# A change to a kernel

A Trainium2 kernel in raw Bass. Each change is traced through the code before it is run; then its result is given, and at the end why.

## The inputs

From the reference program:

~~~python
kernel_name = 'mk_gnn_resnorm_d4_gnn_r32_3bca52'
~~~

The reference program's inputs, by name, type and shape:

~~~text
x: float32 [3125, 128]
src: int32 [100000]
dst: int32 [100000]
edge_attr_16: float32 [100000, 16]
edge_attr_32: float32 [100000, 32]
edge_type_9: int32 [100000]
L0_gnn_Wl1: float32 [128, 128]
L0_gnn_bl1: float32 [128]
L0_gnn_Wr1: float32 [128, 128]
L0_gnn_Wl2: float32 [128, 128]
L0_gnn_bl2: float32 [128]
L0_gnn_Wr2: float32 [128, 128]
L1_gnn_W_msg: float32 [128, 128]
L1_gnn_b_msg: float32 [128]
L1_gnn_edge_embed: float32 [9, 128]
L1_gnn_W_ih: float32 [384, 128]
L1_gnn_W_hh: float32 [384, 128]
L1_gnn_b_ih: float32 [384]
L1_gnn_b_hh: float32 [384]
L2_gnn_vn_emb: float32 [1, 128]
L2_gnn_conv_edge_w: float32 [3, 16, 128]
L2_gnn_conv_edge_b: float32 [3, 128]
L2_gnn_conv_w1: float32 [3, 128, 256]
L2_gnn_conv_b1: float32 [3, 256]
L2_gnn_conv_w2: float32 [3, 256, 128]
L2_gnn_conv_b2: float32 [3, 128]
L2_gnn_bn_gamma: float32 [3, 128]
L2_gnn_bn_beta: float32 [3, 128]
L2_gnn_vn_w1: float32 [2, 128, 256]
L2_gnn_vn_b1: float32 [2, 256]
L2_gnn_vn_g1: float32 [2, 256]
L2_gnn_vn_be1: float32 [2, 256]
L2_gnn_vn_w2: float32 [2, 256, 128]
L2_gnn_vn_b2: float32 [2, 128]
L2_gnn_vn_g2: float32 [2, 128]
L2_gnn_vn_be2: float32 [2, 128]
L3_gnn_Wl0: float32 [128, 128]
L3_gnn_bl0: float32 [128]
L3_gnn_Wr0: float32 [128, 128]
L3_gnn_br0: float32 [128]
L3_gnn_We0: float32 [32, 128]
L3_gnn_att0: float32 [4, 32]
L3_gnn_b0: float32 [128]
L3_gnn_g0: float32 [128]
L3_gnn_be0: float32 [128]
L3_gnn_Wl1: float32 [128, 128]
L3_gnn_bl1: float32 [128]
L3_gnn_Wr1: float32 [128, 128]
L3_gnn_br1: float32 [128]
L3_gnn_We1: float32 [32, 128]
L3_gnn_att1: float32 [4, 32]
L3_gnn_b1: float32 [128]
L3_gnn_g1: float32 [128]
L3_gnn_be1: float32 [128]
L3_gnn_Wl2: float32 [128, 128]
L3_gnn_bl2: float32 [128]
L3_gnn_Wr2: float32 [128, 128]
L3_gnn_br2: float32 [128]
L3_gnn_We2: float32 [32, 128]
L3_gnn_att2: float32 [1, 128]
L3_gnn_b2: float32 [128]
L3_gnn_g2: float32 [128]
L3_gnn_be2: float32 [128]
~~~

## The kernel

This version passes the check below. Parts that the changes do not touch are left out, as marked.

~~~python
import concourse.bass as bass
from concourse import mybir
from contextlib import ExitStack
F32, I32 = mybir.dt.float32, mybir.dt.int32
ALU, ACT, AX = mybir.AluOpType, mybir.ActivationFunctionType, mybir.AxisListType
P = 128
D = 128
N, E = 3125, 100000
TILES = -(-N // P)
NP = TILES * P
CH = 4
GE = CH * P
# ... lines 13 to 19 left out
NSP = STEPS + 12
BF16, F16 = mybir.dt.bfloat16, mybir.dt.float16
TYPES = 9
# ... lines 23 to 26 left out
COLS = [(a, min(512, NP - a)) for a in range(0, NP, 512)]
DVE_SHARE, ACT_SHARE = 72, 96
AHEAD = 7
HALF = NP // 2
COUNTED = NP + TYPES + 1
BLOCKS = [range(4 * b, min(4 * b + 4, TILES)) for b in range(-(-TILES // 4))]
BANKS = len(BLOCKS)
# ... lines 34 to 39 left out
def stages():
    whole = lambda *names: [(*n, False) for n in names]
    pieces = lambda *names: [(*n, True) for n in names]
    def norm(name):
        return pieces(("dve", f"{name} norm stats"), ("act", f"{name} norm root"), ("dve", f"{name} norm out"))
    yield from whole(("pool", "constants"), ("dve", "step tables 1"), ("pe", "sum of tile ends"),
# ... lines 46 to 51 stand in the diff
        yield from pieces(("pe", f"sage {l} neighbours"), ("dve", f"sage {l} mean"), ("pe", f"sage {l} self"),
                          ("dve", f"sage {l} add"), ("act", f"sage {l} relu"))
        if l == 2:
            yield from norm("sage")
        yield from pieces(("pe", f"sage {l} transpose"), ("act", f"sage {l} transposed"))
    yield from whole(("dve", "gru edges"))
    yield from pieces(("pe", "gru messages"), ("act", "gru messages out"), ("pe", "gru r"), ("act", "gru r gate"),
# ... lines 59 to 61 left out
    yield from norm("gru")
    yield from pieces(("pe", "gru transpose"), ("act", "gru transposed"))
    for l in range(3):
        yield from pieces(("pe", f"gin {l} rows"), ("act", f"gin {l} rows out"))
        yield from whole(("dve", f"gin {l} edges"))
        if l < 2:
            yield from whole(("pe", f"gin {l} virtual up"), ("act", f"gin {l} virtual up out"),
                             ("pe", f"gin {l} virtual down"), ("act", f"gin {l} virtual down out"),
                             ("dve", f"gin {l} virtual node"))
        yield from pieces(("dve", f"gin {l} add"), ("pe", f"gin {l} up 0"), ("act", f"gin {l} up 0 out"),
                          ("pe", f"gin {l} up 1"), ("act", f"gin {l} up 1 out"), ("pe", f"gin {l} down"),
                          ("act", f"gin {l} down out"), ("dve", f"gin {l} residual"))
    yield from pieces(("pe", "gin transpose"))
    yield from norm("gin")
    for l in range(3):
        yield from pieces(("pe", f"gat {l} transpose"), ("act", f"gat {l} transposed"), ("pe", f"gat {l} left"),
# ... lines 78 to 81 left out
        yield from whole(("dve", f"gat {l} edges"))
        yield from norm(f"gat {l}")
    yield from pieces(("dve", "gat 2 affine"), ("act", "gat 2 relu"))
    yield from norm("last")
ORDER = list(stages())
ENGINE = {name: engine for engine, name, _ in ORDER}
TURNS = {name: sum(not s[2] for s in ORDER[:k]) for k, (_, name, _) in enumerate(ORDER)}
PIECES = {name: sum(s[2] for s in ORDER[:k]) for k, (_, name, _) in enumerate(ORDER)}
def build(nc, a, out):
    ctx = ExitStack()
    with ctx:
        def sb(name, shape, dt=F32):
            return ctx.enter_context(nc.sbuf_tensor(name, shape, dt))
        def sem(name):
            return ctx.enter_context(nc.semaphore(name))
        res = sb("res", [P, NP])
        ht = sb("ht", [P, NP])
        agg = sb("agg", [P, NSP * 16])
        hr = sb("hr", [P, NP])
        w1 = sb("w1", [P, NP])
        w2 = sb("w2", [P, NP])
# ... lines 103 to 105 left out
        cnt = xr[0:TYPES + 1, :]
        rdeg = sb("rdeg", [P, TILES])
# ... lines 108 to 113 left out
        ident = sb("ident", [P, P])
        iota_d = sb("iota_d", [P, P])
        iota_t = sb("iota_t", [P, TYPES])
# ... lines 117 to 119 left out
        selcnt = sb("selcnt", [TYPES + 1, 1])
        ends, endi, past_g = hr[:, 2000:2000 + GROUPS], hr[0:TILES - 1, 2200:2200 + GROUPS].bitcast(I32), \
            hr[:, 2400:2400 + GROUPS]
        past, gstep = hr[:, 2600:2600 + NSP], hr[:, 2900:2900 + NSP]
        gl = sb("gl", [P, 1])
        steps_to_end = sb("steps_to_end", [TILES - 1, 1], I32)
        type_counts = sb("type_counts", [P, TILES * (TYPES + 1)])
        node_ids = xr[:, NP:NP + HALF].bitcast(F16)
# ... lines 128 to 134 left out
        dloc = sb("dloc", [P, NSP * CH])
# ... lines 136 to 142 left out
        rows_i = hr[0:CROWS, 0:RW].bitcast(I32)
        rows_f = w2[0:CROWS, 0:RW]
        pen = w2[0:CROWS, RW:2 * RW]
        arena = sb("rows_and_onehots", [P, 2 * RING * CH * D])
        Gall = arena[:, 0:RING * CH * D]
        G = [Gall[:, i * CH * D:(i + 1) * CH * D] for i in range(RING)]
        OH = [arena[:, (RING + i) * CH * P:(RING + i + 1) * CH * P] for i in range(RING)]
        TOHB = [sb(f"TOHB{i}", [P, CH, TYPES + 1], BF16) for i in range(2)]
# ... lines 151 to 160 stand in the diff
        ea4 = [hr[:, i * P:(i + 1) * P] for i in range(RING)]
        WT = [hr[:, RING * P + i * CH * 132:RING * P + (i + 1) * CH * 132] for i in range(2)]
        spare = [w[:, k * 512:(k + 1) * 512] for w in (w1, w2) for k in range(6)]
        rows = spare[0:RING]
        OHT, msg, lk = spare[0:RING], spare[RING:RING + 2], spare[RING + 2:RING + 4]
        far = hr[:, 2080:2080 + CH * P]
        OHTB = ([hr[:, 2592 + i * 256:2592 + (i + 1) * 256].bitcast(BF16) for i in range(2)]
# ... lines 168 to 197 left out
        for k in VEC_ROWS:
            n = a[k].shape[1]
            W[k] = sb("r_" + k, [P, n])
            loads.append((W[k][:, :], a[k].to_broadcast([P, n])))
        ps = ctx.enter_context(nc.psum_tensor("ps", [P, 4096], F32))
        def bank(i, n=512, p=P):
            return ps[0:p, 512 * i:512 * i + n]
        table = nc.dram_tensor("node_table", (NP, D), F32, kind="Internal").ap()
        adjacency = nc.dram_tensor("adjacency", (TILES * P, NP), F32, kind="Internal").ap()
        adjacency_t = nc.dram_tensor("adjacency_turned", (TILES * P, NP), F32, kind="Internal").ap()
# ... lines 208 to 210 left out
        turn = sem("turn")
        piece = [sem(f"piece{p}") for p in range(len(COLS))]
        loaded = sem("loaded")
        lists_in = sem("lists_in")
        stored = sem("stored")
        dlink = sem("dlink")
        alink = sem("alink")
        plink = sem("plink")
        fcopy = sem("fcopy")
        n_loads, n_lists = len(loads) + 1, 6
        gathered = [sem(f"gathered{q}") for q in range(RING)]
        edge_rows_in = [sem(f"edge_rows{q}") for q in range(RING)]
# ... lines 223 to 230 stand in the diff
        onehots_stored = [sem(f"onehots_stored{i}") for i in range(2)]
# ... lines 232 to 238 stand in the diff
            d["gathered"], d["gathered before"] = gathered, list(before["gathered"])
            used = [-(-(GROUPS - q) // RING) for q in range(RING)]
            d["landed"], d["passes before"] = groups_landed, len(EDGES)
            before["gathered"] = [b + 16 * CH * k for b, k in zip(before["gathered"], used)]
            d["listed"], d["listed before"] = lists_made, before["listed"]
            before["listed"] += GROUPS // 2 + 1
# ... lines 245 to 259 left out
        def begin(eng, name):
            if TURNS[name]:
                eng.wait_ge(turn, TURNS[name])
            if PIECES[name]:
                for p in range(len(COLS)):
                    eng.wait_ge(piece[p], PIECES[name])
        def by_piece(eng, name):
            assert (name, True) in [s[1:] for s in ORDER]
            eng.wait_ge(turn, TURNS[name])
            for p, (c, w) in enumerate(COLS):
                if PIECES[name]:
                    eng.wait_ge(piece[p], PIECES[name])
                yield p, slice(c, c + w), range(c // P, (c + w) // P)
# ... lines 273 to 277 left out
        def held(eng, semaphore, value):
            if not (isinstance(value, int) and value < 1):
                eng.wait_ge(semaphore, value)
# ... lines 281 to 294 left out
        def columns_of(b):
            return slice(BLOCKS[b][0] * P, (BLOCKS[b][-1] + 1) * P)
        @block.sync
        def _(sp):
            sp.dma_start(src_g[:, 0:CHUNKS], a["src_cols"]).then_inc(lists_in, 16)
            sp.dma_start(endi[:, :], a["dst_ends"].to_broadcast([TILES - 1, GROUPS])).then_inc(lists_in, 16)
# ... lines 301 to 303 left out
            sp.dma_start(res[:, :].rearrange("p (t f) -> p t f", f=D),
# ... lines 305 to 313 left out
            def store_turned(s, u):
                row = s * P if isinstance(s, int) else sp.snap(s * P)
                held(sp, onehots_copied, s + 1)
                for to, staged in ((onehots32, turned32), (onehots16, turned16)):
                    sp.dma_start(to[bass.ds(row, P), :], staged[u % 2]).then_inc(onehots_stored[u % 2], 16)
            def edge_rows(S, l_at, depth, parts, then=None):
                sp.wait_ge(stored, IN_TABLE[l_at])
                def load(s, u):
                    g = sp.value_load(group_i[0:1, bass.ds(s, 1)], min_val=0, max_val=GROUPS - 1)
                    held(sp, S["projected"], s - depth + 1)
                    if "scanned" in S:
                        held(sp, S["scanned"], s - depth + 1)
# ... lines 326 to 330 left out
                with sp.Fori(1, NSG // RING) as j:
                    for u in range(RING):
                        load(j * RING + u, u)
            sp.wait_ge(turn, TURNS["step order"] + 1)
            pen_dst = pen_rows.rearrange("(p k h c) e -> h p k (c e)", k=2, h=4, c=CH)
            for h in range(4):
# ... lines 337 to 357 stand in the diff
                    i = k * TILES + t
                    held(sp, summed_up, TILES + i - len(ADJ) + 1 if i >= len(ADJ) else 0)
                    sp.dma_start(ADJ[i % len(ADJ)], adjacency_t[t * P:(t + 1) * P, :]).then_inc(counts_in[i % len(ADJ)], 16)
            for l in range(3):
                store(f"gin {l} rows out", hr, table)
                def gin_parts(g, u, s, l=l):
                    sp.dma_start(ea1[u % 4][0:64, :], a["ea16"][bass.ds(g * 64, 64), :]).then_inc(GIN[l]["edge_data"][u], 16)
# ... lines 365 to 374 left out
            for l in range(3):
                store(f"gat {l} left out", hr, table)
                H = HEADS[l]
                begin(sp, f"gat {l} edges")
# ... lines 379 to 381 left out
                def gat_parts(g, u, s, l=l, H=H):
                    sp.dma_start(ea4[u][:, :], a["ea32"][bass.ds(g * P, P), :]).then_inc(GAT[l]["edge_data"][u], 16)
                    sp.dma_start(pn[u][0:CH * H, :],
                                 pen_rows[bass.ds(g * 16, CH * H), :]).then_inc(GAT[l]["edge_data"][u], 16)
                    for of, to in ((onehots16, OHTB[u % 4]), (onehots32, OHT[u])):
                        sp.dma_start(to, of[bass.ds(s * P, P), :]).then_inc(GAT[l]["edge_data"][u], 16)
                edge_rows(GAT[l], f"gat {l} edges", 4, gat_parts)
            for p, (c, w) in enumerate(COLS):
                sp.wait_ge(piece[p], PIECES["last norm out"] + 1)
                if c + w <= N:
                    sp.dma_start(out[c:c + w].rearrange("(t p) f -> p t f", p=P),
                                 res[:, c:c + w].rearrange("p (t f) -> p t f", f=D)).then_inc(stored, 16)
                else:
                    assert w == P
                    sp.dma_start(out[c:N], res[0:N - c, c:c + w]).then_inc(stored, 16)
            sp.wait_ge(stored, IN_TABLE["gat 2 edges"] + 16 * len(COLS))
        @block.gpsimd
        def _(pool):
            n = 0
            def link(ins):
                nonlocal n
                n += 1
                ins.then_inc(plink, 1)
                pool.wait_ge(plink, n)
            for m in (ident, ones, selcnt):
# ... lines 407 to 416 left out
            link(pool.affine_select(out=ident[:, :], in_=ident[:, :], compare_op=ALU.not_equal, fill=1.0, base=0,
                                    pattern=[[-1, P]], channel_multiplier=1))
            link(pool.affine_select(out=selcnt[:, :], in_=selcnt[:, :], compare_op=ALU.not_equal, fill=1.0, base=-TYPES,
                                    pattern=[[0, 1]], channel_multiplier=1))
            exact = dict(allow_small_or_imprecise_dtypes=True)
            pool.iota(iota_d[:, :], [[1, P]], base=0, channel_multiplier=0, **exact)
            pool.iota(iota_t[:, :], [[1, TYPES]], base=0, channel_multiplier=0, **exact)
            pool.iota(iota_s[:, :], [[1, NSP]], base=0, channel_multiplier=0, **exact)
            pool.iota(node_ids, [[1, NP]], base=-HALF, channel_multiplier=0, **exact)
            pool.iota(pcol[:, 0:1], [[0, 1]], base=0, channel_multiplier=1, **exact)
            pool.iota(pcol[:, 1:2], [[0, 1]], base=P, channel_multiplier=P, **exact).then_inc(turn, 1)
            def order_fields(s):
                g = pool.value_load(group_i[0:1, bass.ds(s, 1)], min_val=0, max_val=GROUPS - 1)
                pool.tensor_copy(fields[:, bass.ds(s * 16, 16)], packed[:, bass.ds(g * 16, 16)]).then_inc(fcopy, 1)
            pool.wait_ge(turn, TURNS["step order"])
# ... lines 432 to 443 stand in the diff
                    pool.tensor_copy(idx8[slot][:, :], src_g[:, bass.ds(k * 2 * CH, 2 * CH)]).then_inc(S["listed"], 1)
                def fetch_rows(slot, part, S=S):
                    for i in range(part * CH, (part + 1) * CH):
                        q = (2 * slot + part) % RING
                        pool.indirect_dma_start(
                            out=G[q][:, (i % CH) * D:(i % CH + 1) * D], out_offset=None, in_=table[:, :],
                            in_offset=bass.IndirectOffsetOnAxis(ap=idx8[slot][:, i:i + 1], axis=0),
# ... lines 451 to 457 left out
                def fetch_groups(k, slot, S=S, list_rows=list_rows, fetch_rows=fetch_rows, announce=announce):
                    if not (isinstance(k, int) and k < RING // 2):
                        done = pool.value_load(taken_i[0:1, bass.ds(k * 2 + (1 - RING), 1)], min_val=1, max_val=STEPS)
# ... lines 461 to 479 left out
        def _(act):
            n = 0
            def stage(name):
                assert ENGINE[name] == "act"
                begin(act, name)
# ... lines 485 to 491 left out
            def out_of_psum(name, dst, func=ACT.Copy, **more):
                for p, cs, _ in pieces(name):
                    if func == ACT.Copy:
                        act.copy(dst[:, cs], ps[:, cs]).then_inc(piece[p], 1)
                    else:
                        act.activation(dst[:, cs], ps[:, cs], func, **more).then_inc(piece[p], 1)
            def order_fields(s):
                g = act.value_load(group_i[0:1, bass.ds(s, 1)], min_val=0, max_val=GROUPS - 1)
                act.copy(fields[:, bass.ds(s * 16, 16)], packed[:, bass.ds(g * 16, 16)]).then_inc(fcopy, 1)
            act.wait_ge(turn, TURNS["step order"])
            with act.Fori(0, ACT_SHARE // 8) as j:
                for k in range(8):
                    order_fields(j * 8 + (DVE_SHARE + k))
            begin(act, "adjacency")
            act.sem_inc(bank_copied, PARTS)
            for t in range(TILES):
# ... lines 508 to 514 stand in the diff
                    act.wait_ge(bank_counted, steps * PARTS + (b + 1))
                    act.copy(totals[t % 2][:, cs], counted).then_inc(bank_copied, 1)
            out_of_psum("x transposed", ht)
            begin(act, "type counts out")
            for c, w in COLS:
                m = act.copy(cnt[:, c:c + w], ps[0:TYPES + 1, c:c + w])
# ... lines 521 to 535 stand in the diff
                    root_of("sage norm root")
                out_of_psum(f"sage {l} transposed", ht)
            out_of_psum("gru messages out", w2)
            out_of_psum("gru r gate", w1, ACT.Sigmoid, bias=gbias[:, 0:1])
            for p, cs, _ in pieces("gru n"):
                act.activation(w1[:, cs], w1[:, cs], ACT.Tanh, bias=W["col_L1_gnn_b_ih"][:, 2:3]).then_inc(piece[p], 1)
            out_of_psum("gru z gate", w2, ACT.Sigmoid, bias=gbias[:, 1:2])
            root_of("gru norm root")
            out_of_psum("gru transposed", ht, ACT.Identity, bias=vn[:, 0:1])
            for l in range(3):
                out_of_psum(f"gin {l} rows out", hr)
                S = GIN[l]
                begin(act, f"gin {l} edges")
# ... lines 549 to 551 left out
                def copy_turned(s, u):
                    act.wait_ge(onehots_turned, s + 1)
                    held(act, onehots_stored[u % 2], (s - u % 2) * 16)
                    act.copy(turned32[u % 2], bank(4 + u % 2))
                    act.copy(turned16[u % 2], bank(4 + u % 2)).then_inc(onehots_copied, 1)
# ... lines 557 to 566 left out
                if l < 2:
                    stage(f"gin {l} virtual up out")
                    for k in range(2):
                        v = act.activation(vm[:, k:k + 1], ps[:, 512 * k:512 * k + 1], ACT.Relu,
                                           scale=vs1[:, 2 * l + k:2 * l + k + 1], bias=vb1[:, 2 * l + k:2 * l + k + 1])
                    v.then_inc(turn, 1)
                    stage(f"gin {l} virtual down out")
                    act.activation(vt[:, :], ps[:, 0:1], ACT.Relu, scale=vs2[:, l:l + 1],
                                   bias=vb2[:, l:l + 1]).then_inc(turn, 1)
                for k in range(2):
                    out_of_psum(f"gin {l} up {k} out", w2 if k == 0 else hr, ACT.Relu,
# ... lines 578 to 581 left out
            for l in range(3):
# ... lines 583 to 590 left out
                for k in range(3):
                    for p, cs, ts in pieces(f"gat {l} right part {k}"):
                        act.copy(right_parts[:, k, ts.start:ts.stop],
                                 w1[:, cs].rearrange("p (t f) -> p t f", f=D)).then_inc(piece[p], 1)
                begin(act, f"gat {l} edges")
                act.wait_ge(stored, IN_TABLE[f"gat {l} edges"])
                def body(s, u, S=S, H=H, C=C, KH=CH * H):
                    if on(s):
# ... lines 599 to 604 left out
                        act.activation(bank(0, KH), fall[:, 0:KH], ACT.Exp, scale=-1.0)
                        act.activation(wt[:, :, C], fall[:, 0:KH], ACT.Exp, scale=-1.0).then_inc(S["weight"], 1)
                    if on(s + 2):
                        act.wait_ge(S["seg_max"], s + 3)
                        act.copy(segout[u % 2][:, 0:CH * (H + 1)], bank(5, CH * (H + 1))).then_inc(S["seg_out"], 1)
                    held(act, S["onehot"], s + AHEAD)
                    for c in range(CH):
                        act.activation(far[:, c * P:(c + 1) * P], iota_d[:, :], ACT.Abs, scale=-1.0,
                                       bias=dloc[:, bass.ds((s + AHEAD) * CH + c, 1)]).then_inc(S["far"], 1)
                    act.wait_ge(S["far"], (s + AHEAD + 1) * CH)
                    held(act, S["scattered"], s)
# ... lines 616 to 623 left out
        def _(pe):
            def stage(name):
                assert ENGINE[name] == "pe"
                begin(pe, name)
# ... lines 628 to 630 left out
            def transpose_all(name, x):
                for p, _, ts in pieces(name):
                    for t in ts:
                        m = pe.transpose(ps[:, t * P:(t + 1) * P], x[:, t * P:(t + 1) * P], ident[:, :])
                    m.then_inc(piece[p], 1)
            def rows_of(name, xt, w):
                for p, _, ts in pieces(name):
                    for t in ts:
                        m = pe.matmul(ps[:, t * P:(t + 1) * P], xt[:, t * P:(t + 1) * P], w, start=True, stop=True)
                    m.then_inc(piece[p], 1)
            def features_of(name, *terms):
                for p, cs, _ in pieces(name):
                    for k, (w, x) in enumerate(terms):
                        m = pe.matmul(ps[:, cs], w, x[:, cs], start=(k == 0), stop=(k == len(terms) - 1))
                    m.then_inc(piece[p], 1)
            def scatter(s, u, S):
                if not (isinstance(s, int) and s < 2):
                    pe.wait_ge(S["added"], s - 1)
                for c in range(CH):
                    m = pe.matmul(bank(u % 2, P), rows[u][:, c * D:(c + 1) * D], OH[u][:, c * P:(c + 1) * P],
                                  start=(c == 0), stop=(c == CH - 1))
                return m
            stage("sum of tile ends")
            pe.matmul(bank(1, GROUPS, 1), ones[0:TILES - 1, 0:1], past_g[0:TILES - 1, :], start=True, stop=True)
            pe.matmul(bank(0, NSP), ones[0:TILES - 1, :], past[0:TILES - 1, :], start=True, stop=True).then_inc(turn, 1)
            begin(pe, "adjacency")
            def count_edges(s, u):
                t = pe.value_load(tile_i[0:1, bass.ds(s, 1)], min_val=0, max_val=TILES - 1)
                pe.wait_ge(edge_onehots, s + 1)
                for b in range(PARTS):
                    pe.wait_ge(bank_copied, t * PARTS + (b + 1))
                    for c in range(CH):
                        to = ps[:, columns_of(b)] if b < BANKS else bank(BANKS, TYPES + 1)
                        of = SOH[u % 2][c][:, columns_of(b)] if b < BANKS else TOHB[u % 2][:, c, :]
                        m = pe.matmul(to, TARGETS[u % 2][:, c * P:(c + 1) * P], of,
                                      start=(isinstance(s, int) and s == 0 and c == 0), stop=(c == CH - 1),
                                      skip_group_check=True)
                    m.then_inc(bank_counted, 1)
            pe.sem_inc(bank_counted, PARTS)
            walk(pe, count_edges, rounds=2)
# ... lines 671 to 689 stand in the diff
                    m = pe.matmul(to, x[:, j * P:(j + 1) * P], adj[:, j * P:(j + 1) * P],
                                  start=(j == 0), stop=(j == TILES - 1))
                m.then_inc(summed_up, 1)
            turn_tile(0)
            for t in range(TILES):
                if t + 1 < TILES:
# ... lines 696 to 702 stand in the diff
                    i = SUMS.index(name) * TILES + t
                    pe.wait_ge(counts_in[i % len(ADJ)], 16 * (i // len(ADJ) + 1) + FIRST_IN[i % len(ADJ)])
                    pe.wait_ge(sums_out, TILES + i - 3)
                    sum_tile(bank(i % 4, P), x, ADJ[i % len(ADJ)])
            for l in (1, 2):
                if l == 2:
                    sum_rows("sage 2 edges", hr)
                rows_of(f"sage {l} neighbours", agg, W[f"L0_gnn_Wl{l}"][:, :])
                rows_of(f"sage {l} self", ht, W[f"L0_gnn_Wr{l}"][:, :])
                transpose_all(f"sage {l} transpose", hr if l == 1 else res)
            sum_rows("gru edges", res)
            Wih, Whh = ([W[f"L1_gnn_W_{v}h"][:, k * D:(k + 1) * D] for k in range(3)] for v in "ih")
            features_of("gru messages", (W["L1_gnn_W_msg"][:, :], agg), (W["L1_aug"][:, :], cnt))
            features_of("gru r", (Wih[0], w2), (Whh[0], ht))
            features_of("gru hn", (Whh[2], ht))
            features_of("gru in", (Wih[2], w2))
            features_of("gru z", (Wih[1], w2), (Whh[1], ht))
            transpose_all("gru state rows", hr)
            transpose_all("gru transpose", res)
            for l in range(3):
                transpose_all(f"gin {l} rows", ht)
                S = GIN[l]
                begin(pe, f"gin {l} edges")
                def project(s, u, S=S, l=l):
# ... lines 727 to 729 left out
                    pe.matmul(bank(2 + u % 2), ea1[u % 4][:, :], W["L2_conv_edge"][:, l * CH * D:(l + 1) * CH * D],
                              start=True, stop=True).then_inc(S["projected"], 1)
                project(0, 0)
                def body(s, u, S=S, project=project, turns=l == 0):
# ... lines 734 to 737 left out
                    if turns:
                        held(pe, onehots_copied, s - 1)
                        for c in range(CH):
                            m = pe.transpose(bank(4 + u % 2)[:, c * P:(c + 1) * P], OH[u][:, c * P:(c + 1) * P], ident[:, :])
                        m.then_inc(onehots_turned, 1)
                walk(pe, body, rounds=13)
                if l < 2:
                    stage(f"gin {l} virtual up")
                    for k in range(2):
                        m = pe.matmul(ps[:, 512 * k:512 * k + 1], W["L2_gnn_vn_w1"][:, (2 * l + k) * D:(2 * l + k + 1) * D],
                                      vsum[:, :], start=True, stop=True)
                    m.then_inc(turn, 1)
                    stage(f"gin {l} virtual down")
                    for k in range(2):
                        m = pe.matmul(ps[:, 0:1], W["L2_gnn_vn_w2"][:, (2 * l + k) * D:(2 * l + k + 1) * D],
                                      vm[:, k:k + 1], start=(k == 0), stop=(k == 1))
                    m.then_inc(turn, 1)
# ... lines 755 to 758 left out
                features_of(f"gin {l} down", (down[0], w2), (down[1], hr))
            transpose_all("gin transpose", w1)
            for l in range(3):
# ... lines 762 to 765 left out
                transpose_all(f"gat {l} transpose", res if l == 0 else w1)
                rows_of(f"gat {l} left", ht, W[f"L3_gnn_Wl{l}"][:, :])
                rows_of(f"gat {l} right", ht, W[f"L3_gnn_Wr{l}"][:, :])
                begin(pe, f"gat {l} edges")
                term = [bank(1), bank(2)]
                score_t, scan_back, seg_max = bank(3, P, KH), bank(4, KH + CH), bank(5, CH * (H + 1))
                max_of_edge, sums = bank(6, KH), bank(7, H * (C + 1))
                def project(s, u, S=S, l=l):
                    t = pe.value_load(tile_i[0:1, bass.ds(s, 1)], min_val=0, max_val=TILES - 1)
                    right = [xrb[:, bass.ds(t * (3 * D) + k * D, D)] for k in range(3)]
                    pe.wait_ge(S["edge_data"][u], rows_landed(s, u, S))
                    held(pe, S["attended"], s - 1)
# ... lines 778 to 783 left out
                def sum_weighted(s, u, S=S, H=H, C=C):
                    pe.wait_ge(S["weighted"], s + 1)
                    held(pe, S["added"], s)
# ... lines 787 to 791 left out
                def body(s, u, S=S, H=H, C=C, KH=KH, project=project, sum_weighted=sum_weighted):
# ... lines 793 to 800 left out
                    if on(s + 2):
                        pe.wait_ge(S["scanned"], s + 3)
                        pe.matmul(scan_back, scanned[0:KH + CH, :], ident[0:KH + CH, 0:KH + CH], start=True,
# ... lines 804 to 815 left out
                    if on(s + 3):
                        pe.wait_ge(S["score"], s + 4)
                        pe.transpose(score_t, score[(u + 3) % 4][:, 0:KH], ident[:, :]).then_inc(S["score_t"], 1)
# ... lines 819 to 821 left out
        def _(dve):
            n = 0
            def link(ins):
                nonlocal n
                n += 1
                ins.then_inc(dlink, 1)
                dve.wait_ge(dlink, n)
            def stage(name):
                assert ENGINE[name] == "dve"
                begin(dve, name)
# ... lines 832 to 836 left out
            def per_row(name, n):
                return W[name][:, None, :].to_broadcast([P, n, D])
# ... lines 839 to 845 left out
            def norm_out(name, dst, x):
                for p, _, ts in pieces(name):
                    link(dve.reciprocal(rstd[:, ts.start:ts.stop], root[:, ts.start:ts.stop]))
                    for t in ts:
                        ins = dve.tensor_scalar(dst[:, t * D:(t + 1) * D], x[:, t * D:(t + 1) * D], st[:, t, 0:1],
                                                rstd[:, t:t + 1], ALU.subtract, ALU.mult)
                    ins.then_inc(piece[p], 1)
            targets = bank(7, P)
            def one_hot(s, u, S):
                dve.tensor_tensor(OH[u][:, :].rearrange("p (c d) -> p c d", d=P),
                                  dloc[:, bass.ds(s * CH, CH)][:, :, None].to_broadcast([P, CH, P]),
                                  targets[:, None, :].to_broadcast([P, CH, P]), ALU.is_equal).then_inc(S["onehot"], 1)
            def finish(S):
# ... lines 859 to 863 left out
                dve.sem_inc(turn, 1)
            stage("step tables 1")
            dve.wait_ge(lists_in, 16 * n_lists)
            link(dve.tensor_copy(ends[0:TILES - 1, :], endi[:, :]))
            link(dve.tensor_scalar(pcol[:, 2:3], pcol[:, 0:1], float(P - 1), None, ALU.is_equal))
# ... lines 869 to 874 left out
            dve.tensor_scalar(past[0:TILES - 1, :], iota_s[0:TILES - 1, :], gl[0:TILES - 1, 0:1], None,
                              ALU.is_gt).then_inc(turn, 1)
            stage("step tables 2")
            link(dve.tensor_copy(tstep[:, :], bank(0, NSP)))
            link(dve.tensor_tensor(gstep[:, :], iota_s[:, :], tstep[:, :], ALU.subtract))
# ... lines 880 to 886 left out
            link(dve.tensor_tensor(taken_g[:, :], bank(1, GROUPS, 1), iota_s[0:1, 0:GROUPS], ALU.add))
# ... lines 888 to 891 left out
            dve.tensor_scalar(pk[:, 0], chunks(src_g[:, 0:CHUNKS]), float(HALF), None, ALU.subtract)
# ... lines 893 to 897 left out
            dve.tensor_scalar(pk[:, 3], pk[:, 3], 0.0, float(TYPES - 1), ALU.max, ALU.min).then_inc(turn, 1)
            dve.wait_ge(turn, TURNS["step order"])
            def order_fields(s):
                g = dve.value_load(group_i[0:1, bass.ds(s, 1)], min_val=0, max_val=GROUPS - 1)
                dve.tensor_copy(fields[:, bass.ds(s * 16, 16)], packed[:, bass.ds(g * 16, 16)]).then_inc(fcopy, 1)
# ... lines 903 to 910 left out
            link(dve.tensor_tensor(stepped(dloc), fview[:, :, 1], tstep[:, :, None].to_broadcast([P, NSP, CH]),
                                   ALU.subtract))
# ... lines 913 to 915 left out
            link(dve.tensor_tensor(pv[:, :, 1:P], rv[:, :, 1:P], rv[:, :, 0:P - 1], ALU.is_equal))
            link(dve.tensor_scalar(pv[:, :, 1:P], pv[:, :, 1:P], 1.0, BIG, ALU.subtract, ALU.mult))
# ... lines 918 to 927 left out
                link(dve.tensor_scalar(scale[:, :], V[g][:, :], INV, None, ALU.mult))
                link(dve.tensor_tensor(bias[:, :], V[b][:, :], scale[:, :], ALU.mult))
                link(dve.tensor_tensor(bias[:, :], bias[:, :], V[be][:, :], ALU.add))
            link(dve.tensor_tensor(gbias[:, :], V_gru[0][:, 0:2], V_gru[1][:, 0:2], ALU.add))
            dve.tensor_copy(vn[:, :], V["vn_emb"][:, :]).then_inc(turn, 1)
            stage("adjacency")
# ... lines 934 to 942 stand in the diff
                for c in range(CH):
                    m = dve.tensor_scalar(SOH[u % 2][c], node_ids, fields[:, bass.ds(s * 16 + c, 1)], None, ALU.is_equal)
                m.then_inc(edge_onehots, 1)
# ... lines 946 to 955 stand in the diff
                dve.wait_ge(sums_out, first + TILES)
                dve.sem_inc(turn, 1)
            def add_sums(s, u, S):
                t = dve.value_load(tile_i[0:1, bass.ds(s, 1)], min_val=0, max_val=TILES - 1)
                if not (isinstance(s, int) and s < 1):
                    dve.wait_ge(S["added"], s)
# ... lines 962 to 969 stand in the diff
                sums_of(f"sage {l} edges")
                for p, _, ts in pieces(f"sage {l} mean"):
                    for t in ts:
                        cs = slice(t * D, (t + 1) * D)
                        ins = dve.scalar_tensor_tensor(out=w1[:, cs], in0=ps[:, cs], scalar=rdeg[:, t:t + 1],
                                                       in1=W[f"L0_gnn_bl{l}"][:, :], op0=ALU.mult, op1=ALU.add)
                    ins.then_inc(piece[p], 1)
                for p, cs, _ in pieces(f"sage {l} add"):
                    dve.tensor_tensor(w1[:, cs], w1[:, cs], ps[:, cs], ALU.add).then_inc(piece[p], 1)
            for p, cs, ts in pieces("sage norm stats"):
                link(dve.tensor_tensor(w1[:, cs], hr[:, cs], res[:, cs], ALU.add))
                row_stats(p, ts, w1)
            norm_out("sage norm out", res, w1)
            sums_of("gru edges")
            for p, cs, _ in pieces("gru hn gated"):
                dve.scalar_tensor_tensor(out=w1[:, cs], in0=ps[:, cs], scalar=V_gru[1][:, 2:3], in1=w1[:, cs],
                                         op0=ALU.add, op1=ALU.mult).then_inc(piece[p], 1)
            for p, cs, _ in pieces("gru in add"):
                dve.tensor_tensor(w1[:, cs], w1[:, cs], ps[:, cs], ALU.add).then_inc(piece[p], 1)
            for p, cs, _ in pieces("gru state"):
                link(dve.tensor_tensor(hr[:, cs], ht[:, cs], w1[:, cs], ALU.subtract))
                link(dve.tensor_tensor(hr[:, cs], hr[:, cs], w2[:, cs], ALU.mult))
                dve.tensor_tensor(hr[:, cs], hr[:, cs], w1[:, cs], ALU.add).then_inc(piece[p], 1)
            for p, cs, ts in pieces("gru norm stats"):
                link(dve.tensor_tensor(w1[:, cs], ps[:, cs], res[:, cs], ALU.add))
                row_stats(p, ts, w1)
            norm_out("gru norm out", res, w1)
            for l in range(3):
                S = GIN[l]
                stage(f"gin {l} edges")
                link(dve.memset(agg[:, 0:NP], 0.0))
                link(dve.tensor_copy(targets, iota_d[:, :]))
# ... lines 1002 to 1004 left out
                def add_term(s, u, S=S):
                    need = dve.value_load(need_i[0:1, bass.ds(s, 1)], min_val=1, max_val=GROUPS)
                    at = dve.value_load(slot_i[0:1, bass.ds(s, 1)], min_val=0, max_val=(RING - 1) * CH * D)
                    dve.wait_ge(S["landed"], need + S["passes before"] * GROUPS)
                    dve.wait_ge(S["projected"], s + 1)
                    dve.tensor_tensor(rows[u], Gall[:, bass.ds(at, CH * D)], bank(2 + u % 2),
# ... lines 1011 to 1023 left out
                if l < 2:
                    stage(f"gin {l} virtual node")
                    dve.tensor_tensor(vn[:, :], vn[:, :], vt[:, :], ALU.add).then_inc(turn, 1)
# ... lines 1027 to 1034 left out
            for p, cs, ts in pieces("gin norm stats"):
                link(dve.tensor_tensor(w1[:, cs], ps[:, cs], res[:, cs], ALU.add))
                row_stats(p, ts, w1)
            norm_out("gin norm out", res, w1)
            slot_of = [dve.alloc_register(f"slot_of_step{u}") for u in range(RING)]
            tile_of = [dve.alloc_register(f"tile_of_step{u}") for u in range(RING)]
            for l in range(3):
# ... lines 1042 to 1046 left out
                for p, cs, ts in pieces(f"gat {l} left out"):
                    dve.tensor_tensor(tiled(hr[:, cs]), tiled(ps[:, cs]), per_row(f"L3_gnn_bl{l}", len(ts)),
                                      ALU.add).then_inc(piece[p], 1)
                for p, cs, ts in pieces(f"gat {l} right out"):
                    dve.tensor_tensor(tiled(w1[:, cs]), tiled(ps[:, cs]), per_row(f"L3_gnn_br{l}", len(ts)),
                                      ALU.add).then_inc(piece[p], 1)
                for k in (1, 2):
                    for p, cs, ts in pieces(f"gat {l} right rest {k}"):
                        dve.tensor_tensor(tiled(w1[:, cs]), tiled(w1[:, cs]),
                                          right_parts[:, k - 1, ts.start:ts.stop], ALU.subtract).then_inc(piece[p], 1)
                stage(f"gat {l} edges")
# ... lines 1058 to 1060 left out
                term = [bank(1), bank(2)]
                score_t, scan_back, seg_max = bank(3, P, KH), bank(4, KH + CH), bank(5, CH * (H + 1))
                max_of_edge, sums = bank(6, KH), bank(7, HC)
                att = W[f"L3_gnn_att{l}"]
                def load_tile(s, u):
                    dve.reg_load(tile_of[u], tile_i[0:1, bass.ds(s, 1)])
# ... lines 1067 to 1086 left out
                def max_drop(s, u):
                    dve.wait_ge(S["new_max"], s + 1)
                    dve.tensor_tensor(mdif[u % 2][:, 0:H], tile_max[0], mnew[:, 0:H],
                                      ALU.subtract).then_inc(S["max_drop"], 1)
# ... lines 1091 to 1114 left out
                def attend(s, u):
                    dve.wait_ge(S["leaky"], s + 1)
                    dve.tensor_tensor(lk[u % 2].rearrange("p (c f) -> p c f", f=D),
                                      term[u % 2].rearrange("p (c f) -> p c f", f=D), att[:, None, :].to_broadcast([P, CH, D]), ALU.mult).then_inc(S["attended"], 1)
# ... lines 1119 to 1123 left out
                def below_max(s, u):
                    dve.wait_ge(S["max_of_edge"], s + 1)
                    dve.tensor_tensor(by_chunk(delta[:, 0:KH]), by_chunk(score[u % 4][:, 0:KH], True),
                                      by_chunk(max_of_edge), ALU.subtract).then_inc(S["delta"], 1)
                def seg_rhs(s, u):
                    lst = last[:, bass.ds(s * CH, CH)]
                    dve.wait_ge(S["scan_back"], s + 1)
                    dve.tensor_tensor(by_chunk(segrhs[:, 0:CH * (H + 1)]), by_chunk(scan_back, True),
                                      lst[:, :, None].to_broadcast([P, CH, H + 1]), ALU.mult).then_inc(S["seg_rhs"], 1)
# ... lines 1133 to 1144 left out
                def weigh(s, u):
                    dve.wait_ge(S["weight"], s + 1)
                    wt = WT[u % 2][:, 0:KH * (C + 1)].rearrange("p (k c) -> p k c", c=C + 1)
                    dve.tensor_tensor(wt[:, :, 0:C],
                                      rows_of_step(u).rearrange("p (k c) -> p k c", c=C),
                                      bank(0, KH)[:, :, None].to_broadcast([P, KH, C]), ALU.mult).then_inc(S["weighted"], 1)
# ... lines 1151 to 1249 left out
~~~

## The check

Each version is built for the chip and then run in the instruction-level simulator with its race detector on. The run must end, and the outputs must be finite and agree with the reference within bounds. A version can fail by a data race, a semaphore race, a deadlock, NaN or inf, wrong values, a read of memory that it has not written, or a refusal by the build. The simulator fills memory that was never written with NaN and refuses most reads of bytes that still belong to an earlier tile.

## Change 1, to the kernel above

~~~diff
--- before.py
+++ after.py
@@ -46,6 +46,7 @@
                      ("dve", "step tables 2"))
     yield from whole(("dve", "step order"), ("dve", "adjacency"))
     yield from pieces(("pe", "transpose x"), ("act", "x transposed"))
+    yield from whole(("dve", "type differences"))
     yield from whole(("pe", "type counts"), ("act", "type counts out"))
     for l in (1, 2):
         yield from whole(("dve", f"sage {l} edges"))
@@ -151,10 +152,10 @@
         SOH = [[x[:, i * HALF:(i + 1) * HALF].bitcast(BF16) for x in (w1, w2) for i in range(2)],
                [x[:, i * HALF:(i + 1) * HALF].bitcast(BF16) for x in (hr, ht) for i in range(2)]]
         TARGETS = [xr[:, i * CH * P // 2:(i + 1) * CH * P // 2].bitcast(BF16) for i in range(2)]
-        local_ids = node_ids[:, HALF:HALF + P]
         totals = [arena[:, i * COUNTED:(i + 1) * COUNTED] for i in range(2)]
-        by_target = [w1[:, :], w2[:, :]]
-        by_source = [arena[:, 0:NP], arena[:, NP:2 * NP], hr[:, :]]
+        by_target = [w1[:, :], w2[:, :], hr[:, :]]
+        by_source = [arena[:, 0:NP], arena[:, NP:2 * NP]]
+        types_of_tile = hr[:, 0:TILES * (TYPES + 1)]
         ADJ = [w1[:, :], w2[:, :], arena[:, 0:NP], arena[:, NP:2 * NP]]
         ea1 = [sb(f"ea1{i}", [65, P]) for i in range(4)]
         pn = [sb(f"pn{i}", [16, P]) for i in range(RING)]
@@ -223,8 +224,10 @@
         pairs_begun = sem("pairs_begun")
         lists_made, groups_landed = sem("lists_made"), sem("groups_landed")
         edge_onehots, bank_counted = sem("edge_onehots"), sem("bank_counted")
-        bank_copied, tile_counted, counts_out = sem("bank_copied"), sem("tile_counted"), sem("counts_out")
-        blocks_turned, blocks_copied, turned_stored = sem("blocks_turned"), sem("blocks_copied"), sem("turned_stored")
+        bank_copied = sem("bank_copied")
+        counts_out = [sem(f"counts_out{i}") for i in range(2)]
+        blocks_apart, blocks_turned, blocks_copied = sem("blocks_apart"), sem("blocks_turned"), sem("blocks_copied")
+        turned_stored = [sem(f"turned_stored{i}") for i in range(2)]
         counts_in = [sem(f"counts_in{i}") for i in range(len(ADJ))]
         summed_up, sums_out = sem("summed_up"), sem("sums_out")
         onehots_turned, onehots_copied = sem("onehots_turned"), sem("onehots_copied")
@@ -232,7 +235,8 @@
         ALL_STORED = [32 * (STEPS // 2 + NSG - STEPS), 32 * (STEPS // 2)]
         PARTS = BANKS + 1
         FLUSH = 32
-        FIRST_IN = [16 * len(range(i, TILES, 2)) if i < 2 else 0 for i in range(len(ADJ))]
+        TILES_OF = [len(range(i, TILES, 2)) for i in range(2)]
+        FIRST_IN = [16 * len(range(i, TILES, 3)) if i < 3 else 0 for i in range(len(ADJ))]
         before = dict(rows=0, listed=0, gathered=[0] * RING)
         def sems(name, *kinds, rows=0):
             d = {k: sem(f"{name}_{k}") for k in ("onehot", "scattered", "added", *kinds)}
@@ -337,21 +341,25 @@
                 sp.dma_start(pen_dst[h], pen.rearrange("p (k x) -> p k x", k=2)).then_inc(stored, 16)
             begin(sp, "adjacency")
             for t in range(TILES):
-                counted = totals[(t + 1) % 2]
-                sp.wait_ge(tile_counted, t + 1)
-                sp.dma_start(adjacency[t * P:(t + 1) * P, :], counted[:, 0:NP]).then_inc(counts_out, 16)
+                counted = totals[t % 2]
+                sp.wait_ge(bank_copied, PARTS * (t + 2))
+                sp.dma_start(adjacency[t * P:(t + 1) * P, :], counted[:, 0:NP]).then_inc(counts_out[t % 2], 16)
                 sp.dma_start(type_counts[:, t * (TYPES + 1):(t + 1) * (TYPES + 1)],
-                             counted[:, NP:COUNTED]).then_inc(counts_out, 16)
+                             counted[:, NP:COUNTED]).then_inc(counts_out[t % 2], 16)
             begin(sp, "sage 1 edges")
-            sp.wait_ge(counts_out, FLUSH * TILES)
-            for t in range(TILES + 1):
-                if t < TILES:
-                    held(sp, blocks_turned, BANKS * (t - 1))
-                    sp.dma_start(by_target[t % 2], adjacency[t * P:(t + 1) * P, :]).then_inc(counts_in[t % 2], 16)
-                if t > 0:
-                    sp.wait_ge(blocks_copied, BANKS * t)
-                    sp.dma_start(adjacency_t[(t - 1) * P:t * P, :], by_source[(t - 1) % 3]).then_inc(turned_stored, 16)
-            sp.wait_ge(turned_stored, 16 * TILES)
+            for i in range(2):
+                sp.wait_ge(counts_out[i], FLUSH * TILES_OF[i])
+            for t in range(-2, TILES):
+                if t + 2 < TILES:
+                    if t >= 1:
+                        sp.wait_ge(blocks_turned, BANKS * (t + 1))
+                    sp.dma_start(by_target[(t + 2) % 3],
+                                 adjacency[(t + 2) * P:(t + 3) * P, :]).then_inc(counts_in[(t + 2) % 3], 16)
+                if t >= 0:
+                    sp.wait_ge(blocks_copied, BANKS * (t + 1))
+                    sp.dma_start(adjacency_t[t * P:(t + 1) * P, :], by_source[t % 2]).then_inc(turned_stored[t % 2], 16)
+            for i in range(2):
+                sp.wait_ge(turned_stored[i], 16 * TILES_OF[i])
             for k, name in enumerate(SUMS):
                 begin(sp, name)
                 for t in range(TILES):
@@ -432,12 +440,6 @@
             with pool.Fori(0, (NSP - DVE_SHARE - ACT_SHARE) // 8) as j:
                 for i in range(8):
                     order_fields(j * 8 + (DVE_SHARE + ACT_SHARE + i))
-            begin(pool, "adjacency")
-            link(pool.memset(totals[1], 0.0))
-            for t in range(TILES):
-                old, new = totals[(t + 1) % 2], totals[t % 2]
-                pool.wait_ge(bank_copied, PARTS * (t + 2))
-                pool.tensor_tensor(old, new, old, ALU.subtract).then_inc(tile_counted, 1)
             for S, name in zip(ALL, EDGES):
                 pool.wait_ge(stored, IN_TABLE[name])
                 def list_rows(k, slot, S=S):
@@ -508,7 +510,7 @@
                 steps = STEPS
                 if t < TILES - 1:
                     steps = act.value_load(steps_to_end[t:t + 1, 0:1], min_val=1, max_val=STEPS)
-                held(act, counts_out, FLUSH * t)
+                held(act, counts_out[t % 2], FLUSH * (t // 2))
                 for b in range(PARTS):
                     cs = columns_of(b) if b < BANKS else slice(NP, COUNTED)
                     counted = ps[:, cs] if b < BANKS else bank(BANKS, TYPES + 1)
@@ -521,15 +523,16 @@
             m.then_inc(turn, 1)
             begin(act, "sage 1 edges")
             for t in range(TILES):
-                if t >= 3:
-                    act.wait_ge(turned_stored, 16 * (t - 2))
-                    act.wait_ge(summed_up, t - 2)
+                if t >= 2:
+                    act.wait_ge(turned_stored[t % 2], 16 * (t // 2))
+                    act.wait_ge(summed_up, t - 1)
                 for b in range(BANKS):
                     act.wait_ge(blocks_turned, BANKS * t + b + 1)
-                    act.copy(by_source[t % 3][:, columns_of(b)], ps[:, columns_of(b)]).then_inc(blocks_copied, 1)
+                    act.copy(by_source[t % 2][:, columns_of(b)], ps[:, columns_of(b)]).then_inc(blocks_copied, 1)
             for l in (1, 2):
                 if l == 1:
-                    act.wait_ge(turned_stored, 16 * TILES)
+                    for i in range(2):
+                        act.wait_ge(turned_stored[i], 16 * TILES_OF[i])
                 for p, cs, _ in pieces(f"sage {l} relu"):
                     act.activation(hr[:, cs], w1[:, cs], ACT.Relu).then_inc(piece[p], 1)
                 if l == 2:
@@ -671,19 +674,21 @@
             pe.wait_ge(loaded, 16 * n_loads)
             transpose_all("transpose x", res)
             stage("type counts")
-            pe.wait_ge(counts_out, FLUSH * TILES)
             for t in range(TILES):
                 m = pe.transpose(ps[0:TYPES + 1, t * P:(t + 1) * P],
-                                 type_counts[:, t * (TYPES + 1):(t + 1) * (TYPES + 1)], ident[:, :])
+                                 types_of_tile[:, t * (TYPES + 1):(t + 1) * (TYPES + 1)], ident[:, :])
             m.then_inc(turn, 1)
             begin(pe, "sage 1 edges")
             def turn_tile(t):
-                pe.wait_ge(counts_in[t % 2], 16 * (t // 2 + 1))
+                if t == 0:
+                    pe.wait_ge(counts_in[0], 16)
                 for b in range(BANKS):
                     if t:
+                        pe.wait_ge(blocks_apart, BANKS * (t - 1) + b + 1)
                         pe.wait_ge(blocks_copied, BANKS * (t - 1) + b + 1)
+                    counted = by_target[max(t - 1, 0) % 3]
                     for j in BLOCKS[b]:
-                        m = pe.transpose(ps[:, j * P:(j + 1) * P], by_target[t % 2][:, j * P:(j + 1) * P], ident[:, :])
+                        m = pe.transpose(ps[:, j * P:(j + 1) * P], counted[:, j * P:(j + 1) * P], ident[:, :])
                     m.then_inc(blocks_turned, 1)
             def sum_tile(to, x, adj):
                 for j in range(TILES):
@@ -696,7 +701,7 @@
                     turn_tile(t + 1)
                 pe.wait_ge(blocks_copied, BANKS * (t + 1))
                 held(pe, sums_out, t)
-                sum_tile(bank(BANKS, P), res, by_source[t % 3])
+                sum_tile(bank(BANKS, P), res, by_source[t % 2])
             def sum_rows(name, x):
                 begin(pe, name)
                 for t in range(TILES):
@@ -934,9 +939,9 @@
             dve.wait_ge(stored, STORES)
             def edge_onehots_of(s, u):
                 held(dve, bank_counted, s * PARTS)
-                for c in range(CH):
-                    dve.tensor_scalar(TARGETS[u % 2][:, c * P:(c + 1) * P], local_ids, dloc[:, bass.ds(s * CH + c, 1)], None,
-                                      ALU.is_equal)
+                dve.tensor_tensor(TARGETS[u % 2].rearrange("p (c d) -> p c d", d=P),
+                                  dloc[:, bass.ds(s * CH, CH)][:, :, None].to_broadcast([P, CH, P]),
+                                  iota_d[:, None, :].to_broadcast([P, CH, P]), ALU.is_equal)
                 dve.tensor_tensor(TOHB[u % 2][:, :, 0:TYPES],
                                   fields[:, bass.ds(s * 16 + 12, CH)][:, :, None].to_broadcast([P, CH, TYPES]),
                                   iota_t[:, None, :].to_broadcast([P, CH, TYPES]), ALU.is_equal)
@@ -946,10 +951,26 @@
             walk(dve, edge_onehots_of, rounds=2)
             dve.wait_ge(bank_copied, PARTS * (TILES + 1))
             dve.sem_inc(turn, 1)
+            def tell_apart(t):
+                total, last_total = by_target[t % 3], by_target[(t - 1) % 3]
+                dve.wait_ge(counts_in[t % 3], 16 * (t // 3 + 1))
+                if t == 1:
+                    dve.wait_ge(counts_in[0], 16)
+                    dve.wait_ge(blocks_turned, BANKS)
+                for b in range(BANKS):
+                    cs = columns_of(b)
+                    dve.tensor_tensor(last_total[:, cs], total[:, cs], last_total[:, cs],
+                                      ALU.subtract).then_inc(blocks_apart, 1)
             def sums_of(name):
                 stage(name)
                 first = 0 if name not in SUMS else TILES * (1 + SUMS.index(name))
+                if not first:
+                    tell_apart(1)
                 for t in range(TILES):
+                    if not first and t + 2 < TILES:
+                        if t:
+                            dve.wait_ge(blocks_apart, BANKS * (t + 1))
+                        tell_apart(t + 2)
                     dve.wait_ge(summed_up, first + t + 1)
                     summed = bank((first + t - TILES) % 4, P) if first else bank(BANKS, P)
                     dve.tensor_copy(agg[:, t * P:(t + 1) * P], summed).then_inc(sums_out, 1)
@@ -962,8 +983,15 @@
                 dve.wait_ge(S["scattered"], s + 1)
                 w = agg[:, bass.ds(t * P, P)]
                 dve.tensor_tensor(w, w, bank(u % 2, P), ALU.add).then_inc(S["added"], 1)
-            dve.wait_ge(counts_out, FLUSH * TILES)
-            link(dve.tensor_scalar(rdeg[:, :], type_counts[:, :].rearrange("p (t k) -> p t k", k=TYPES + 1)[:, :, TYPES], 1.0,
+            stage("type differences")
+            for i in range(2):
+                dve.wait_ge(counts_out[i], FLUSH * TILES_OF[i])
+            T1 = TYPES + 1
+            dve.tensor_copy(types_of_tile[:, 0:T1], type_counts[:, 0:T1])
+            dve.tensor_tensor(types_of_tile[:, T1:TILES * T1], type_counts[:, T1:TILES * T1],
+                              type_counts[:, 0:(TILES - 1) * T1], ALU.subtract).then_inc(turn, 1)
+            dve.wait_ge(turn, TURNS["type differences"] + 1)
+            link(dve.tensor_scalar(rdeg[:, :], types_of_tile.rearrange("p (t k) -> p t k", k=T1)[:, :, TYPES], 1.0,
                                    None, ALU.max))
             link(dve.reciprocal(rdeg[:, :], rdeg[:, :]))
             for l in (1, 2):
~~~

### Trace

1. The diff, hunk by hunk.
- `stages`: a whole DVE stage "type differences" goes in before "type counts".
- Buffers: `local_ids` goes; `by_target` becomes w1, w2, hr; `by_source` becomes two arena halves; `types_of_tile` is `hr[:, 0:250]`.
- Semaphores: `tile_counted` goes; `counts_out` and `turned_stored` become pairs; `blocks_apart` is new; `FIRST_IN` counts modulo 3; `TILES_OF` is added.
- Sync: running totals are stored straight from `totals[t % 2]`; tiles reload two ahead.
- Pool: the subtraction and its memset go.
- Act: paired waits, two-deep `by_source`.
- PE: type transposes read `types_of_tile`; `turn_tile` waits on `blocks_apart`.
- DVE: `TARGETS` by one `tensor_tensor`; `tell_apart`; the "type differences" code; `rdeg` from `types_of_tile`.

2. Sizes. TILES = 25, NP = 3200, COUNTED = 3210, BANKS = 7, PARTS = 8. `TILES_OF` is [13, 12]. `FIRST_IN` is 16 times 9, 8, 8, then 0. `far` at 2080 with `WT` at RING*128 + 2*528 gives RING = 8, so the arena has 8192 columns: two totals take 6420 and two sources 6400. All fit.

3. Storing totals: is a total complete when it is stored? `act.sem_inc(bank_copied, PARTS)` gives 8, each tile adds 8, so tile t ends at 8(t+2), the value sync waits for. At t = 0 that is 16, at t = 24 it is 208. Before rewriting a buffer, act holds `counts_out[t % 2]` at 32*(t//2): t = 2 needs 32, both DMAs of tile 0; t = 24 needs 384, tiles 0 to 22. No later tile of that parity is in flight then, so the full count can only mean landed data.

4. The pool block took with it `begin(pool, "adjacency")` and waits on `bank_copied`. The next pool work waits on `stored, IN_TABLE[name]`, which comes after the gin rows are stored, hence after the arena's use for ADJ. The memset of `totals[1]` is not needed, since nothing subtracts there any more.

5. `TARGETS`: `local_ids` began at node id -1600 + 1600 = 0, so it held 0..127, as does `iota_d`. The pool writes `iota_d` before its last iota raises `turn`. The operands match the shape of `one_hot`; all start at partition 0, and the output is [128, 4, 128] BF16 in SBUF. The product is the same.

6. Reloads, first trips. Sync at t = -2 loads tile 0 into w1, at -1 tile 1 into w2, at 0 tile 2 into hr, none behind `blocks_turned`. At t = 1 it waits for 14 and loads tile 3 into w1, which held the tile 1 difference that PE has read by then. At t = 2, 21 covers w2; at t = 22, 161 covers tiles 0 to 22 and tile 24 goes to w1. `counts_in` per slot reaches 16*(t//3+1); the next DMA on a slot is issued only after the former has landed and been consumed.

7. `tell_apart`. For t = 1 it waits `counts_in[1]` >= 16, `counts_in[0]` >= 16 and `blocks_turned` >= 7, so PE has finished with w1 before the difference replaces it. PE's `turn_tile(1)` reads `by_target[0]` block by block behind `blocks_apart` b+1. For t = 2 it writes w2, which `tell_apart(1)` read. That is a write after a read on the same engine, block b seven instructions later. From t = 3 a `blocks_apart` wait stands there (14 at loop trip 1). The subtraction is exactly in place, and fp32 `tensor_tensor` has no two-port mode, so in-place is harmless.

8. Can the ring deadlock? `turn_tile(t+1)` needs `tell_apart(t+1)`, which runs in DVE trip t-1, after `summed_up` t-1, which is `sum_tile(t-2)`, already issued on PE. Its load needs `blocks_turned` 7t, from `turn_tile(t-1)`. Act's copy of tile t needs `summed_up` t-1, again `sum_tile(t-2)`, and `turned_stored` of tile t-2, which sync issues after `blocks_copied` 7(t-1). At t = 24 `tell_apart` stops after tile 24 and the last `sum_tile(24)` needs only `sums_out` 24. The chain advances.

9. Who holds `hr[:, 0:250]`? SOH[1] lived there; DVE leaves "adjacency" only after `bank_copied` 208, so PE is done with it. "x transposed" writes ht, not hr. DVE writes all 250 columns (10, then 240) and the last write raises `turn`; PE reads them under "type counts" after that. Values: the total of tile t minus tile t-1, tile 0 as is. Correct.

10. A further reader of that place: after `.then_inc(turn, 1)` DVE does `dve.wait_ge(turn, TURNS["type differences"] + 1)` and then `link(dve.tensor_scalar(rdeg[:, :], types_of_tile...[:, :, TYPES], ...))`. Before the change this read the dedicated `type_counts`. What stops sync's load of tile 2 from overwriting hr under it? Sync passes `begin(sp, "sage 1 edges")` when `turn` counts "type differences", "type counts" and "type counts out". The DVE increment among these belongs to the `tensor_tensor` before the `rdeg` read; the other two are PE and act, neither of which waits on anything DVE does after it. The pieces waited for are those of "transpose x" and "x transposed". `counts_out` belongs to earlier DMAs. The load `by_target[2]` at sync t = 0 has no `blocks_turned` wait, as `t >= 1` is false.

11. Does `link` help? It raises `dlink`, which only DVE waits on. DVE's next signals to others, `blocks_apart` and `sums_out`, gate PE, not this load: sync's three first loads are issued before its first `blocks_copied` wait. So DVE's read of columns 9, 19, ..., 249 of hr and the DMA write of hr[:, 0:3200] have no edge between them. The Trainium skill says engines are parallel and order only through semaphores. In time the read will usually come first, as 25 transposes and seven copies intervene, but no wait assures it.

12. Remaining: act's copies into the arena follow `turn` from a DVE stage that waited for all `counts_out`. At l = 1 relu writes hr long after the last difference was turned. Later SUMS waits add `FIRST_IN` correctly.

13. Arithmetic, counts and progress all hold. The one fault is the `rdeg` read of hr against the sync load of tile 2, which a detector of unordered accesses should report at the start of "sage 1 edges". The forecast is a data race.

Verdict before the run: it fails with a data race (chance of passing: 14 in 100).

### Result

The version failed with a data race.

~~~text
RaceCondition: Single-core race (core 0)
WRITE(hr) without proper synchronization with prior op READ(hr) which is DVE instruction #1444, but this WRITE is only synchronized with DVE instructions through #1443. The current op is SDMA packets on HWDGE queue of SP (qSPDynamicHW) engines 0,1,2,3,4,5,6,7,8,9,10,11,12,13,14,15 (#118 on engine 0).
Prior Instruction I-64610 : DVE TensorScalarPtr wait:S[turn]>=7 out=[dt.float32@rdeg_set:[[25, 128], [1, 25]]] in=[dt.float32@hr_set+9:[[3200, 128], [10, 25]], 1] op0=AluOpType.max reverse0=False op1=AluOpType.bypass reverse1=False apply_transpose=False is_tensor_scalar_addr=False is_scalar_tensor_tensor=False is_tensor_tensor_scan=False negate_second_output=False  update:S[dlink]++1
Current Instruction I-207 :  SP DMACopy out=[dt.float32@hr_set:[[3200, 128], [1, 3200]]] in=[dt.float32@adjacency_set+819200:[[3200, 128], [1, 3200]]] queue=qSPDynamicHW mode=Copy oob_is_err=True cce_op=AluOpType.bypass single_packet=False ant_dge_precooked=True  update:S[counts_in2]+=16
~~~

## Trying a fix

Steps 10 and 11 found this fault. The READ is the `rdeg` `tensor_scalar`, DVE #1444; #1443 is the `tensor_tensor` that raises `turn`. Offset 819200 is 256 * 3200, so the WRITE is sync's load of tile 2 into `hr`. The read must precede that `turn` increment.

~~~diff
--- before.py
+++ after.py
@@ -989,9 +989,9 @@
             T1 = TYPES + 1
             dve.tensor_copy(types_of_tile[:, 0:T1], type_counts[:, 0:T1])
-            dve.tensor_tensor(types_of_tile[:, T1:TILES * T1], type_counts[:, T1:TILES * T1],
-                              type_counts[:, 0:(TILES - 1) * T1], ALU.subtract).then_inc(turn, 1)
+            link(dve.tensor_tensor(types_of_tile[:, T1:TILES * T1], type_counts[:, T1:TILES * T1],
+                                   type_counts[:, 0:(TILES - 1) * T1], ALU.subtract))
+            dve.tensor_scalar(rdeg[:, :], types_of_tile.rearrange("p (t k) -> p t k", k=T1)[:, :, TYPES], 1.0,
+                              None, ALU.max).then_inc(turn, 1)
             dve.wait_ge(turn, TURNS["type differences"] + 1)
-            link(dve.tensor_scalar(rdeg[:, :], types_of_tile.rearrange("p (t k) -> p t k", k=T1)[:, :, TYPES], 1.0,
-                                   None, ALU.max))
             link(dve.reciprocal(rdeg[:, :], rdeg[:, :]))
             for l in (1, 2):
~~~

`link` makes the differences complete before `rdeg` reads them. That read now raises `turn`, so PE and the load of tile 2 both come after it, and the DVE wait still guards the in-place reciprocal. The stage still adds exactly one to `turn`; `dlink` grows by one through its own counter. No buffer changes. The remaining risk is a later fault in the `tell_apart` ring that the first stop hid, though its recounted waits hold. Chance of passing: 87 in 100.

The patched version passed the check.

The run confirms that reading the degrees before raising `turn` closes the race; the patched version was not run on a chip. It cures the fault and gives up only PE's freedom to start "type counts" beside that read. The forecast's "`dlink` grows by one" is false: the stage has two `link` calls before and after the patch. Another place to mend, not run here, is SP's load of tile 2: a wait for `blocks_apart` >= 1 before it would do, since DVE issues `tell_apart(1)` only after its `link` has waited for the `rdeg` read, and `tell_apart(1)` does not need tile 2.

## Why change 1 failed

Engines run in parallel and only semaphores order them, as the Trainium skill's overview states; an increment carries only the work up to the instruction that raises it. Before the change, `rdeg` read the dedicated `type_counts`, and hr was not a target of the tile reloads.

A chip has no such order either, so the counts in hr could be overwritten before `rdeg` reads them. 25 transposes and seven copies usually come between, so damage is possible but unlikely (not run).

The trace in hindsight. The trace's forecast was right. Step 10 decided it, by asking what stops the tile 2 load from overwriting hr under the `rdeg` read, and step 11 closed the way out by showing that `dlink` gates nothing but DVE. Both hold. The "only" at the end of step 8 is false, since `sum_tile(24)` waits for `blocks_copied` 175 as well as `sums_out` 24; and `tell_apart(24)` runs in DVE trip 22. The step's conclusion stands.

Step 4 rests partly on unprinted lines (`IN_TABLE`, `EDGES`). The patched version keeps the rest of change 1, so its pass settles for the checker the doubts in steps 3 and 6 to 8: the paired `counts_out`, the three-deep loads, the in-place `tell_apart` and the progress of the ring. It says nothing of a chip.

To carry over. When a change moves a read from a dedicated buffer onto one that a later DMA refills, check that the refill waits for a signal that comes after the last read has completed: one raised by the last reader, or by work ordered after it. A signal raised by the last writer before that read is not enough.
